# A change to a kernel

A Trainium2 kernel in raw Bass. Each change is traced through the code before it is run; then its result is given, and at the end why.

## The inputs

From the reference program:

~~~python
kernel_name = 'mk_adj_preln_d1_adj_r2_326f29'
_drawn_inputs = setup_inputs
def setup_inputs(seed: int=0):
    np.random.seed(seed)
    _w = jnp.asarray
    def _rec_inputs():
        import jax
        import jax.numpy as jnp
        _gk = jax.random.key(seed)
        x = -0.0006058 + 1.001 * jax.random.normal(jax.random.fold_in(_gk, 1), (4096, 128), jnp.float32)
        _w = (1.0 + jnp.arange(4096, dtype=jnp.float32)) ** (-0.5)
        _w = _w / _w.mean()
        _pij = jnp.clip(0.00390625 * _w[:, None] * _w[None, :], 0.0, 1.0)
        _a = jax.random.uniform(jax.random.fold_in(_gk, 2), (4096, 4096)) < _pij
        adj = _a.astype(jnp.int32)
        return (x, adj)
    x, adj = _rec_inputs()
    def _L0_gnn_setup():
        import jax, jax.numpy as jnp
        import numpy as np
        N, F = (4000, 128)
        NEG_SLOPE = 0.2
        key = jax.random.key(seed)
        k1, k2, k3, k4, k5, k6, k7 = jax.random.split(key, 7)
        node_embeddings = jax.random.normal(k1, (N, F), dtype=jnp.float32)
        adj_matrix = jax.random.randint(k2, (N, N), 0, 2, dtype=jnp.int32)
        s = 1.0 / np.sqrt(F)
        W_w = jax.random.uniform(k3, (F, F), dtype=jnp.float32, minval=-s, maxval=s)
        W_b = jax.random.uniform(k4, (F,), dtype=jnp.float32, minval=-s, maxval=s)
        s2 = 1.0 / np.sqrt(2 * F)
        a_src = jax.random.uniform(k5, (F,), dtype=jnp.float32, minval=-s2, maxval=s2)
        a_dst = jax.random.uniform(k6, (F,), dtype=jnp.float32, minval=-s2, maxval=s2)
        a_b = jax.random.uniform(k7, (), dtype=jnp.float32, minval=-s2, maxval=s2)
        return {'node_embeddings': node_embeddings, 'adj_matrix': adj_matrix, 'W_w': W_w, 'W_b': W_b, 'a_src': a_src, 'a_dst': a_dst, 'a_b': a_b}
    _L0_gnn_all = _L0_gnn_setup()
    _L0_gnn_in = {k: v for k, v in _L0_gnn_all.items() if k in ('W_w', 'W_b', 'a_src', 'a_dst', 'a_b')}
    del _L0_gnn_all
    return {'x': x, 'adj': adj, 'L0_gnn_W_w': _L0_gnn_in['W_w'], 'L0_gnn_W_b': _L0_gnn_in['W_b'], 'L0_gnn_a_src': _L0_gnn_in['a_src'], 'L0_gnn_a_dst': _L0_gnn_in['a_dst'], 'L0_gnn_a_b': _L0_gnn_in['a_b']}
def setup_inputs(seed=0):
    import zlib
    import numpy as np
    out = dict(_drawn_inputs(seed))
    spreads = {}
    factors = {'L0_gnn_a_src': 8.0, 'L0_gnn_a_dst': 5.812}
    for name, (base, spread) in spreads.items():
        noise = np.random.default_rng([zlib.crc32(name.encode()), seed]).standard_normal(out[name].shape)
        drawn = base * np.exp(spread * noise) if base else spread * noise
        out[name] = jnp.asarray(drawn.astype(out[name].dtype))
    for name, factor in factors.items():
        out[name] = (out[name] * factor).astype(out[name].dtype)
    return out
~~~

## The kernel

This version passes the check below.

~~~python
from contextlib import ExitStack
import concourse.bass as bass
from concourse import mybir
def graph_attention_kernel(nc, x, adj, W_w, W_b, a_src, a_dst, a_b, ident_in, out):
    f32, f16, f8 = mybir.dt.float32, mybir.dt.float16, mybir.dt.float8e4
    i32, u32 = mybir.dt.int32, mybir.dt.uint32
    ALU = mybir.AluOpType
    ACT = mybir.ActivationFunctionType
    AX = mybir.AxisListType
    N, F = x.shape
    P = 128
    Q, C, B, K = 4, 8, 32, 4
    TILES = N // P
    EPS, SLOPE = 1e-5, 0.2
    ONE = 2.0 ** 14
    H_NORM = float(F) ** 0.5 * 1.001
    MASKED = -3e38
    RING = 4
    LEAD = RING - 1
    SPREAD = 10.0
    ACT_SIGNS = (1, 2)
    PAD = F + 1
    EDGE = 0x38383838
    x_v = x.rearrange("(q c b k) f -> q b c (k f)", q=Q, c=C, b=B, k=K)
    adj_q = adj.rearrange("(s c a k) (q j) -> c k s q a j", s=Q, c=C, a=B, k=K, q=Q)
    adj_rows = adj.rearrange("(q c b k) j -> c k q b j", q=Q, c=C, b=B, k=K)
    out_rows = out.rearrange("(q c b k) f -> c k q b f", q=Q, c=C, b=B, k=K)
    ctx = ExitStack()
    with ctx:
        def sb(name, shape, dt=f32):
            return ctx.enter_context(nc.sbuf_tensor(name, shape, dt))
        def sem(name):
            return ctx.enter_context(nc.semaphore(name))
        x_sb = sb("x_sb", [P, TILES, F])
        xn = sb("xn", [P, TILES, F])
        AT = sb("AT", [P, 2, C, 512], u32)
        hT = AT[:, 1].bitcast(f32).rearrange("p c i -> p (c i)")
        raw = sb("raw", [P, RING, 2, 1024], i32)
        adj8 = sb("adj8", [P, RING, 2048], f8)
        lo_mask = sb("lo_mask", [P, RING, 512], u32)
        hi_mask = sb("hi_mask", [P, RING, 512], u32)
        BD = sb("BD", [P, TILES, 2, 2, PAD], f16)
        nt_col = sb("nt_col", [P, TILES])
        B_col = sb("B_col", [P, TILES])
        D_col = sb("D_col", [P, TILES])
        A_col = sb("A_col", [P, TILES])
        C_col = sb("C_col", [P, TILES])
        red = sb("red", [P, 3])
        v3 = sb("v3", [3, 4])
        glob = sb("glob", [P, 4])
        ga = sb("ga", [P, 2, 2 * PAD])
        acc = sb("acc", [P, 2, 2 * PAD])
        tot = sb("tot", [P, 2, PAD + 1])
        attn = sb("attn", [P, 2, F])
        res = sb("res", [P, 2, F])
        H = sb("H", [P, TILES, F + 1])
        W_sb = sb("W_sb", [F, F])
        Ws = sb("Ws", [F, F])
        WsT = sb("WsT", [F, F])
        ident = sb("ident", [P, P])
        ones = sb("ones", [P, P])
        diag_b = sb("diag_b", [P, P])
        diag_e = sb("diag_e", [P, P])
        b_bc = sb("b_bc", [P, F])
        e_bc = sb("e_bc", [P, F])
        w_st = sb("w_st", [F, 2])
        w_src_bc = sb("w_src_bc", [F, P])
        w_dst_bc = sb("w_dst_bc", [F, P])
        bias_bc = sb("bias_bc", [F, P])
        junk = sb("junk", [F, F])
        b_col = sb("b_col", [F, 1])
        a_cols = sb("a_cols", [F, 2])
        ab_bc = sb("ab_bc", [P, 1])
        c_st = sb("c_st", [P, 2])
        vec = sb("vec", [P, 16])
        stats = sb("stats", [P, TILES, 6])
        mean = sb("mean", [P, TILES])
        var = sb("var", [P, TILES])
        rstd = sb("rstd", [P, TILES])
        tmp = sb("tmp", [P, TILES])
        s_col = sb("s_col", [P, TILES])
        t_col = sb("t_col", [P, TILES])
        s_bc = sb("s_bc", [P, N])
        flag = sb("flag", [P, 4], i32)
        t_bc = s_bc
        g_adj = raw[:, 0:2].rearrange("p r s j -> p (r s j)")
        g_pen = AT[:, 0].bitcast(f32).rearrange("p c i -> p (c i)")
        g_e = xn.rearrange("p t f -> p (t f)")
        g_pt = lo_mask[:, 0:2].bitcast(f32).rearrange("p r (k i) -> p r k i", k=K)
        g_max = sb("g_max", [P, 2])
        g_den = sb("g_den", [P, 1])
        g_out = sb("g_out", [P, F])
        ps = ctx.enter_context(nc.psum_tensor("ps", [P, 8, 512], f32))
        small_in = sem("small_in")
        x_in = [sem(f"x_in{i}") for i in range(4)]
        ssq_ready = sem("ssq_ready")
        scaled_ready = sem("scaled_ready")
        weights_in_psum = sem("weights_in_psum")
        weights_ready = sem("weights_ready")
        var_ready = sem("var_ready")
        std_ready = sem("std_ready")
        xn_ready = sem("xn_ready")
        xnT_in_psum = sem("xnT_in_psum")
        hT_ready = sem("hT_ready")
        H_in_psum = sem("H_in_psum")
        H_ready = sem("H_ready")
        st_ready = sem("st_ready")
        tbc_in_psum = sem("tbc_in_psum")
        tbc_ready = sem("tbc_ready")
        dve_order = sem("dve_order")
        act_gate = sem("act_gate")
        pe_gate = sem("pe_gate")
        sbc_in_psum = sem("sbc_in_psum")
        sbc_ready = sem("sbc_ready")
        red_ready = sem("red_ready")
        red_in_psum = sem("red_in_psum")
        v3_ready = sem("v3_ready")
        glob_in_psum = sem("glob_in_psum")
        glob_ready = sem("glob_ready")
        flag_ready = sem("flag_ready")
        factors_ready = sem("factors_ready")
        tables_hi_ready = sem("tables_hi_ready")
        raw_in = [sem(f"raw_in{i}") for i in range(RING)]
        raw_converted = sem("raw_converted")
        halves_turned = sem("halves_turned")
        act_signs = sem("act_signs")
        dve_signs = sem("dve_signs")
        lo_masks = sem("lo_masks")
        masks_ready = sem("masks_ready")
        steps_used = sem("steps_used")
        group_done = sem("group_done")
        ga_ready = sem("ga_ready")
        banks_free = sem("banks_free")
        evict_order = sem("evict_order")
        attn_ready = sem("attn_ready")
        res_ready = sem("res_ready")
        res_stored = [sem(f"res_stored{i}") for i in range(2)]
        g_adj_in = sem("g_adj_in")
        g_adj_free = sem("g_adj_free")
        g_e_ready = sem("g_e_ready")
        g_p_ready = sem("g_p_ready")
        g_pT_in_psum = sem("g_pT_in_psum")
        g_pT_ready = sem("g_pT_ready")
        g_pt_used = sem("g_pt_used")
        g_out_ready = sem("g_out_ready")
        g_out_stored = sem("g_out_stored")
        block = ctx.enter_context(nc.Block())
        @block.sync
        def _(sp):
            sp.dma_start(W_sb[:], W_w[:, :]).then_inc(small_in, 16)
            sp.dma_start(ident[:], ident_in[:, :]).then_inc(small_in, 16)
            sp.dma_start(b_col[:], W_b.rearrange("(f o) -> f o", o=1)).then_inc(small_in, 16)
            sp.dma_start(a_cols[:, 0:1], a_src.rearrange("(f o) -> f o", o=1)).then_inc(small_in, 16)
            sp.dma_start(a_cols[:, 1:2], a_dst.rearrange("(f o) -> f o", o=1)).then_inc(small_in, 16)
            sp.dma_start(ab_bc[:], a_b[0:1, 0:1].partition_broadcast(P)).then_inc(small_in, 16)
            for i in range(4):
                for c in (2 * i, 2 * i + 1):
                    sp.dma_start(x_sb[:, K * c:K * c + K, :].rearrange("p k f -> p (k f)"),
                                 x_v[:, :, c, :]).then_inc(x_in[i], 16)
            def load(h, c, k, pair):
                for i in range(2):
                    sp.dma_start(raw[:, h % RING, i, :], adj_q[c, k, 2 * pair + i]).then_inc(raw_in[h % RING], 16)
            for h in range(8 + RING):
                if h >= RING:
                    sp.wait_ge(raw_converted, h - RING + 1)
                load(h, h // 8, h % 8 // 2, h % 2)
            sp.wait_ge(flag_ready, 1)
            fast = sp.value_load(flag[0:1, 0:1], min_val=0, max_val=1)
            with sp.If(fast == 1):
                for i in range(2):
                    sp.sem_inc(res_stored[i], 16)
                def store(m):
                    for k in range(K):
                        sp.wait_ge(res_ready, 4 * m + (k + 3))
                        sp.dma_start(out_rows[m, k], res[:, k % 2, :]).then_inc(res_stored[k % 2], 16)
                def loads(m, r0, r1):
                    for r in range(r0, r1):
                        sp.wait_ge(raw_converted, 8 * m + (r - RING + 1))
                        load(r, m + r // 8, r % 8 // 2, r % 2)
                loads(0, 8 + RING, 19)
                with sp.Fori(0, C - 3) as m:
                    store(m)
                    loads(m, 19, 27)
                store(C - 3)
                loads(C - 3, 19, 24)
                store(C - 2)
                store(C - 1)
                for i in range(2):
                    sp.wait_ge(res_stored[i], 16 + 16 * TILES // 2)
            with sp.Else():
                for i in range(RING):
                    sp.wait_ge(raw_in[i], 32 * 3)
                sp.sem_inc(g_out_stored, 16)
                with sp.Fori(0, C) as c:
                    for k in range(K):
                        t = c * K + k
                        sp.wait_ge(g_adj_free, t + 1)
                        sp.dma_start(g_adj[:], adj_rows[c, k]).then_inc(g_adj_in, 16)
                        sp.wait_ge(g_out_ready, t + 2)
                        sp.dma_start(out_rows[c, k], g_out[:]).then_inc(g_out_stored, 16)
                sp.wait_ge(g_out_stored, 16 * TILES + 16)
        @block.scalar
        def _(act):
            act.wait_ge(small_in, 96)
            nc.scalar.activation(junk[:], W_sb[:], ACT.Square, accum_out=vec[:, 0:1]).then_inc(ssq_ready, 1)
            act.wait_ge(ssq_ready, 1)
            nc.scalar.activation(vec[:, 1:2], vec[:, 0:1], ACT.Sqrt).then_inc(ssq_ready, 1)
            def convert(h, at):
                act.wait_ge(raw_in[at % RING], (h // RING if isinstance(h, int) else h) * 32 + 32)
                if at >= RING:
                    act.wait_ge(halves_turned, at - RING + 1)
                nc.scalar.activation(adj8[:, at % RING, :], raw[:, at % RING].rearrange("p s j -> p (s j)"),
                                     ACT.Sign, saturate=False).then_inc(raw_converted, 1)
            for h in range(3):
                convert(h, h)
            act.wait_ge(var_ready, 1)
            nc.scalar.activation(rstd[:], var[:], ACT.Sqrt).then_inc(std_ready, 1)
            for g in range(8):
                act.wait_ge(xnT_in_psum, g + 1)
                nc.scalar.activation(hT[:, 512 * g:512 * g + 512], ps[:, g % 2, :], ACT.Relu).then_inc(hT_ready, 1)
                if g % 2:
                    convert(3 + g // 2, 3 + g // 2)
            convert(7, 7)
            act.wait_ge(flag_ready, 1)
            fast = act.value_load(flag[0:1, 0:1], min_val=0, max_val=1)
            with act.If(fast == 1):
                nc.scalar.activation(B_col[:], t_col[:], ACT.Exp, bias=glob[:, 0:1])
                nc.scalar.activation(D_col[:], t_col[:], ACT.Exp, bias=glob[:, 1:2], scale=SLOPE)
                nc.scalar.activation(A_col[:], A_col[:], ACT.Exp)
                nc.scalar.activation(C_col[:], C_col[:], ACT.Exp).then_inc(factors_ready, 1)
                act.wait_ge(weights_ready, 2)
                def sbc(g):
                    act.wait_ge(sbc_in_psum, g + 1)
                    nc.scalar.activation(s_bc[:, 512 * g:512 * g + 512], ps[:, 4 + g % 2, :], ACT.Identity,
                                         bias=c_st[:, 0:1]).then_inc(sbc_ready, 1)
                for g in range(8):
                    sbc(g)
                def tables_hi(c):
                    for t in range(K * c, K * c + K):
                        nc.scalar.activation(BD[:, t, 0, 0, :], H[:, t, :], ACT.Copy, scale=B_col[:, t:t + 1])
                        last = nc.scalar.activation(BD[:, t, 1, 0, :], H[:, t, :], ACT.Copy,
                                                    scale=D_col[:, t:t + 1])
                    last.then_inc(tables_hi_ready, 1)
                def step(m, r, build=False, turn=True):
                    c, ss = r % 8, m + r // 8
                    if build:
                        tables_hi(c)
                    if turn:
                        act.wait_ge(raw_in[r % RING], m * 64 + (32 * (r // RING) + 96))
                        act.wait_ge(halves_turned, 8 * m + (r + 5))
                        act.sem_inc(act_gate, 1)
                        nc.scalar.activation(adj8[:, r % RING, :], raw[:, r % RING].rearrange("p s j -> p (s j)"),
                                             ACT.Sign, saturate=False).then_inc(raw_converted, 1)
                    act.wait_ge(steps_used, 8 * m + (r + 1))
                    act.sem_inc(act_gate, 1)
                    signs = lo_mask[:, r % RING].bitcast(mybir.dt.int8).rearrange("p (i k) -> p k i", k=K)
                    for k in range(ACT_SIGNS[c % 2]):
                        last = nc.scalar.activation(signs[:, k], s_bc[:, bass.ds(ss * 512, 512)], ACT.Sign,
                                                    bias=t_col[:, K * c + k:K * c + k + 1])
                    last.then_inc(act_signs, 1)
                def evict(m):
                    for k in range(K):
                        if k < K - 1:
                            act.wait_ge(group_done, 3 * m + (k + 1))
                        else:
                            act.wait_ge(steps_used, 8 * m + (8 + RING))
                        act.wait_ge(banks_free, 4 * m + (k + 3))
                        act.sem_inc(act_gate, 1)
                        nc.scalar.activation(ga[:, k % 2, :], ps[:, k, 0:2 * PAD], ACT.Copy,
                                             scale=A_col[:, bass.ds(4 * m + k, 1)]).then_inc(ga_ready, 1)
                act.wait_ge(factors_ready, 1)
                act.wait_ge(H_ready, 8)
                act.wait_ge(sbc_ready, 8)
                for r in range(LEAD):
                    step(0, r, build=True)
                for r in range(LEAD, LEAD + 8):
                    step(0, r, build=r < 8)
                evict(0)
                with act.Fori(1, C - 2) as m:
                    for r in range(LEAD, LEAD + 8):
                        step(m, r)
                    evict(m)
                for r in range(LEAD, LEAD + 8):
                    step(C - 2, r, turn=r < 8)
                evict(C - 2)
                for r in range(LEAD, 8):
                    step(C - 1, r, turn=False)
                evict(C - 1)
            with act.Else():
                act.wait_ge(weights_ready, 2)
                for g in range(8):
                    act.wait_ge(tbc_in_psum, g + 1)
                    nc.scalar.activation(t_bc[:, 512 * g:512 * g + 512], ps[:, 4 + g % 2, :], ACT.Identity,
                                         bias=c_st[:, 1:2]).then_inc(tbc_ready, 1)
                with act.Fori(0, TILES) as t:
                    act.wait_ge(g_e_ready, t + 1)
                    nc.scalar.activation(g_e[:, :], g_e[:, :], ACT.Exp, bias=g_max[:, 1:2]).then_inc(g_p_ready, 1)
                    for g in range(8):
                        act.wait_ge(g_pT_in_psum, t * 8 + g + 1)
                        if g >= 2:
                            act.wait_ge(g_pt_used, t * 8 + (g + 7))
                        nc.scalar.copy(g_pt[:, g % 2], ps[:, g % 2, :].rearrange("p (a b) -> p a b", a=4)
                                       ).then_inc(g_pT_ready, 1)
        @block.vector
        def _(dve):
            order = [0]
            def link(ins):
                order[0] += 1
                ins.then_inc(dve_order, 1)
                dve.wait_ge(dve_order, order[0])
            V = nc.vector
            at_v = AT[:].rearrange("p x c (k q a) -> p x k q c a", k=K, q=Q)
            def turn(parity, r):
                for i in range(2):
                    last = V.transpose(at_v[:, parity, r // 2, 2 * (r % 2) + i],
                                       adj8[:, r % RING, 1024 * i:1024 * i + 1024].bitcast(u32)
                                       .rearrange("p (c b) -> p c b", c=C))
                last.then_inc(halves_turned, 1)
            V.memset(ones[:], 1.0)
            V.memset(red[:], 0.0)
            link(V.memset(H[:, :, F:F + 1], ONE))
            dve.wait_ge(small_in, 96)
            link(V.scalar_tensor_tensor(out=vec[:, 2:3], in0=b_col[:], scalar=-1.0, in1=b_col[:],
                                        op0=ALU.mult, op1=ALU.max))
            dve.wait_ge(ssq_ready, 2)
            link(V.scalar_tensor_tensor(out=vec[:, 3:4], in0=vec[:, 1:2], scalar=H_NORM, in1=vec[:, 2:3],
                                        op0=ALU.mult, op1=ALU.add))
            link(V.tensor_scalar(vec[:, 3:4], vec[:, 3:4], 1e-15, 1e37, ALU.max, ALU.min))
            link(V.tensor_scalar(vec[:, 4:5].bitcast(i32), vec[:, 3:4].bitcast(i32), 0x7F800000, None,
                                 ALU.bitwise_and))
            link(V.reciprocal(vec[:, 5:6], vec[:, 4:5]))
            link(V.tensor_scalar(vec[:, 5:6], vec[:, 5:6], ONE, None, ALU.mult))
            link(V.tensor_scalar(vec[:, 6:7], b_col[:], vec[:, 5:6], None, ALU.mult))
            V.tensor_scalar(Ws[:], W_sb[:], vec[:, 5:6], None, ALU.mult)
            V.tensor_scalar(diag_b[:], ident[:], vec[:, 6:7], None, ALU.mult)
            V.tensor_scalar(diag_e[:], ident[:], vec[:, 4:5], None, ALU.mult)
            V.tensor_scalar(bias_bc[:], ones[:], b_col[:], None, ALU.mult).then_inc(scaled_ready, 1)
            dve.wait_ge(weights_in_psum, 1)
            V.tensor_copy(WsT[:], ps[:, 7, 0:128])
            V.tensor_copy(b_bc[:], ps[:, 7, 128:256])
            V.tensor_copy(e_bc[:], ps[:, 7, 256:384])
            V.tensor_scalar(c_st[:, 0:1], ps[:, 7, 386:387], ab_bc[:], None, ALU.add)
            V.tensor_copy(c_st[:, 1:2], ps[:, 7, 387:388])
            V.tensor_copy(w_st[:], ps[:, 7, 384:386]).then_inc(weights_ready, 1)
            dve.wait_ge(weights_ready, 1)
            V.tensor_scalar(w_src_bc[:], ones[:], w_st[:, 0:1], None, ALU.mult)
            V.tensor_scalar(w_dst_bc[:], ones[:], w_st[:, 1:2], None, ALU.mult).then_inc(weights_ready, 1)
            for i in range(4):
                dve.wait_ge(x_in[i], 32)
                for t in range(8 * i, 8 * i + 8):
                    last = V.bn_stats(stats[:, t, :], x_sb[:, t, :])
            link(last)
            link(V.tensor_tensor(mean[:], stats[:, :, 1], stats[:, :, 4], ALU.add))
            link(V.tensor_tensor(tmp[:], stats[:, :, 1], stats[:, :, 4], ALU.subtract))
            link(V.tensor_scalar(mean[:], mean[:], 0.5, None, ALU.mult))
            link(V.tensor_tensor(tmp[:], tmp[:], tmp[:], ALU.mult))
            link(V.tensor_tensor(var[:], stats[:, :, 2], stats[:, :, 5], ALU.add))
            link(V.tensor_scalar(var[:], var[:], 1.0 / F, EPS, ALU.mult, ALU.add))
            V.scalar_tensor_tensor(out=var[:], in0=tmp[:], scalar=0.25, in1=var[:],
                                   op0=ALU.mult, op1=ALU.add).then_inc(var_ready, 1)
            dve.wait_ge(std_ready, 1)
            link(V.reciprocal(rstd[:], rstd[:]))
            link(V.tensor_tensor(tmp[:], rstd[:], rstd[:], ALU.mult))
            link(V.tensor_tensor(tmp[:], tmp[:], var[:], ALU.mult))
            link(V.tensor_scalar(tmp[:], tmp[:], -0.5, 1.5, ALU.mult, ALU.add))
            link(V.tensor_tensor(rstd[:], rstd[:], tmp[:], ALU.mult))
            for g in range(8):
                for t in range(4 * g, 4 * g + 4):
                    last = V.tensor_scalar(xn[:, t, :], x_sb[:, t, :], mean[:, t:t + 1], rstd[:, t:t + 1],
                                           ALU.subtract, ALU.mult)
                last.then_inc(xn_ready, 1)
                if g < 3:
                    dve.wait_ge(raw_converted, g + 1)
                    turn(0, g)
            for g in range(8):
                dve.wait_ge(H_in_psum, g + 1)
                V.tensor_tensor(H[:, 4 * g:4 * g + 4, 0:F], ps[:, 2 + g % 2, :].rearrange("p (a f) -> p a f", a=4),
                                b_bc[:].unsqueeze(1).to_broadcast([P, 4, F]), ALU.add).then_inc(H_ready, 1)
                if g % 2:
                    dve.wait_ge(raw_converted, 4 + g // 2)
                    turn(0, 3 + g // 2)
            st = ps[:, 6, 0:2 * TILES].rearrange("p (t s) -> p t s", s=2)
            V.tensor_scalar(s_col[:], st[:, :, 0], c_st[:, 0:1], None, ALU.add)
            V.tensor_scalar(t_col[:], st[:, :, 1], c_st[:, 1:2], None, ALU.add).then_inc(st_ready, 1)
            dve.wait_ge(st_ready, 1)
            V.tensor_copy(red[:, 2:3], vec[:, 3:4])
            V.tensor_reduce(red[:, 0:1], t_col[:], AX.X, ALU.max)
            link(V.tensor_scalar(nt_col[:], t_col[:], -1.0, None, ALU.mult))
            V.tensor_reduce(red[:, 1:2], nt_col[:], AX.X, ALU.max).then_inc(red_ready, 1)
            dve.wait_ge(red_in_psum, 1)
            link(V.tensor_reduce(v3[:, 0:1], ps[0:3, 7, 0:128], AX.X, ALU.max))
            V.tensor_scalar(v3[:, 1:4], ident[0:3, 0:3], v3[:, 0:1], None, ALU.mult).then_inc(v3_ready, 1)
            dve.wait_ge(glob_in_psum, 1)
            link(V.tensor_copy(glob[:, 1:4], ps[:, 7, 0:3]))
            V.tensor_scalar(A_col[:], s_col[:], glob[:, 1:2], 0.8, ALU.add, ALU.mult)
            link(V.tensor_tensor(glob[:, 0:1], glob[:, 1:2], glob[:, 2:3], ALU.add))
            V.tensor_scalar(glob[:, 0:1], glob[:, 0:1], SPREAD, None, ALU.is_le)
            link(V.tensor_scalar(glob[:, 3:4], glob[:, 3:4], 1e15, None, ALU.is_le))
            V.tensor_tensor(flag[:, 0:1], glob[:, 0:1], glob[:, 3:4], ALU.mult)
            link(V.tensor_scalar(C_col[:], A_col[:], -1.0, 0.0, ALU.mult, ALU.min))
            V.tensor_scalar(A_col[:], A_col[:], 0.0, None, ALU.min)
            V.tensor_scalar(glob[:, 0:1], glob[:, 1:2], -1.0, None, ALU.mult)
            link(V.tensor_scalar(glob[:, 1:2], glob[:, 1:2], -SLOPE, None, ALU.mult))
            dve.wait_ge(raw_converted, 8)
            turn(0, 7)
            dve.sem_inc(flag_ready, 1)
            fast = dve.value_load(flag[0:1, 0:1], min_val=0, max_val=1)
            with dve.If(fast == 1):
                dve.sem_inc(banks_free, 4)
                def tables_lo(c):
                    dve.wait_ge(tables_hi_ready, c + 1)
                    for t in range(K * c, K * c + K):
                        for part, col in ((0, B_col), (1, D_col)):
                            V.scalar_tensor_tensor(out=BD[:, t, part, 1, :], in0=H[:, t, :], scalar=col[:, t:t + 1],
                                                   in1=BD[:, t, part, 0, :], op0=ALU.mult, op1=ALU.subtract)
                def step(m, parity, r, build=False, turned=True):
                    c, ss = r % 8, m + r // 8
                    dve.wait_ge(steps_used, 8 * m + (r + 1))
                    signs = lo_mask[:, r % RING].bitcast(mybir.dt.uint8).rearrange("p (i k) -> p k i", k=K)
                    for k in range(ACT_SIGNS[c % 2], K):
                        last = V.tensor_scalar(signs[:, k], s_bc[:, bass.ds(ss * 512, 512)],
                                               nt_col[:, K * c + k:K * c + k + 1], float(EDGE & 255), ALU.is_lt, ALU.mult)
                    last.then_inc(dve_signs, 1)
                    if turned:
                        if r == 8:
                            dve.wait_ge(masks_ready, 8 * m + 8)
                        dve.wait_ge(raw_converted, 8 * m + (r + 9))
                        turn((parity + r // 8 + 1) % 2, r % 8)
                    if build:
                        tables_lo(c)
                    dve.wait_ge(dve_signs, 8 * m + (r + 1))
                    dve.wait_ge(act_signs, 8 * m + (r + 1))
                    if c == 0:
                        dve.wait_ge(halves_turned, 8 * ss + 8)
                    adjT = AT[:, (parity + r // 8) % 2, c, :]
                    V.scalar_tensor_tensor(out=lo_mask[:, r % RING], in0=adjT, scalar=EDGE, in1=lo_mask[:, r % RING],
                                           op0=ALU.bitwise_and, op1=ALU.bitwise_and).then_inc(lo_masks, 1)
                    dve.wait_ge(lo_masks, 8 * m + (r + 1))
                    V.scalar_tensor_tensor(out=hi_mask[:, r % RING], in0=adjT, scalar=EDGE, in1=lo_mask[:, r % RING],
                                           op0=ALU.bitwise_and, op1=ALU.bitwise_xor).then_inc(masks_ready, 1)
                def evict(m):
                    for k in range(K):
                        dve.wait_ge(ga_ready, 4 * m + (k + 1))
                        V.scalar_tensor_tensor(out=acc[:, k % 2, :], in0=ps[:, 4 + k, 0:2 * PAD],
                                               scalar=C_col[:, bass.ds(4 * m + k, 1)], in1=ga[:, k % 2, :],
                                               op0=ALU.mult, op1=ALU.add).then_inc(banks_free, 1)
                        dve.wait_ge(banks_free, 4 * m + (k + 5))
                        V.tensor_tensor(tot[:, k % 2, 0:PAD], acc[:, k % 2, 0:PAD], acc[:, k % 2, PAD:2 * PAD],
                                        ALU.add).then_inc(evict_order, 1)
                        dve.wait_ge(evict_order, 8 * m + (2 * k + 1))
                        V.reciprocal(tot[:, k % 2, PAD:PAD + 1], tot[:, k % 2, F:F + 1]).then_inc(evict_order, 1)
                        dve.wait_ge(evict_order, 8 * m + (2 * k + 2))
                        dve.wait_ge(res_ready, 4 * m + (k + 1))
                        V.scalar_tensor_tensor(out=attn[:, k % 2, :], in0=tot[:, k % 2, 0:F],
                                               scalar=tot[:, k % 2, PAD:PAD + 1], in1=e_bc[:],
                                               op0=ALU.mult, op1=ALU.mult).then_inc(attn_ready, 1)
                dve.wait_ge(sbc_ready, 8)
                dve.wait_ge(factors_ready, 1)
                for r in range(LEAD):
                    step(0, 0, r, build=True)
                for r in range(LEAD, LEAD + 8):
                    step(0, 0, r, build=r < 8)
                evict(0)
                with dve.Fori(0, (C - 4) // 2) as pair:
                    for odd in (1, 0):
                        m = 2 * pair + (2 - odd)
                        for r in range(LEAD, LEAD + 8):
                            step(m, odd, r)
                        evict(m)
                for m in (C - 3, C - 2):
                    for r in range(LEAD, LEAD + 8):
                        step(m, m % 2, r, turned=m < C - 2 or r < 8)
                    evict(m)
                for r in range(LEAD, 8):
                    step(C - 1, 1, r, turned=False)
                evict(C - 1)
            with dve.Else():
                dve.wait_ge(st_ready, 1)
                dve.wait_ge(tbc_ready, 8)
                pen_v = g_pen[:].rearrange("p (c k q b) -> p q c b k", c=C, k=K, q=Q)
                adj_v = g_adj[:].rearrange("p (q c b k) -> p q c b k", q=Q, c=C, b=B)
                base = order[0]
                LINKS = 6
                dve.sem_inc(g_adj_free, 1)
                dve.sem_inc(g_out_ready, 1)
                with dve.Fori(0, TILES) as t:
                    step = [0]
                    def glink(ins):
                        step[0] += 1
                        ins.then_inc(dve_order, 1)
                        dve.wait_ge(dve_order, t * LINKS + (base + step[0]))
                    dve.wait_ge(g_adj_in, t * 16 + 16)
                    for q in range(Q):
                        last = V.tensor_scalar(pen_v[:, q], adj_v[:, q], 0.0, MASKED, ALU.is_equal, ALU.mult)
                    last.then_inc(g_adj_free, 1)
                    dve.wait_ge(g_pt_used, t * 8 + 8)
                    glink(V.tensor_scalar(g_e[:, :], t_bc[:], s_col[:, bass.ds(t, 1)], None, ALU.add))
                    glink(V.scalar_tensor_tensor(out=g_e[:, :], in0=g_e[:, :], scalar=SLOPE, in1=g_e[:, :],
                                                 op0=ALU.mult, op1=ALU.max))
                    glink(V.tensor_tensor(g_e[:, :], g_e[:, :], g_pen[:], ALU.add))
                    glink(V.tensor_reduce(g_max[:, 0:1], g_e[:, :], AX.X, ALU.max))
                    V.tensor_scalar(g_max[:, 1:2], g_max[:, 0:1], -1e38, -1.0, ALU.max, ALU.mult).then_inc(g_e_ready, 1)
                    dve.wait_ge(g_pt_used, t * 8 + 16)
                    glink(V.reciprocal(g_den[:], ps[:, 2, F:F + 1]))
                    dve.wait_ge(g_out_stored, t * 16 + 16)
                    glink(V.scalar_tensor_tensor(out=g_out[:], in0=ps[:, 2, 0:F], scalar=g_den[:], in1=e_bc[:],
                                                 op0=ALU.mult, op1=ALU.mult))
                    V.tensor_tensor(g_out[:], g_out[:], x_sb[:, bass.ds(t, 1), :].rearrange("p o f -> p (o f)"),
                                    ALU.add).then_inc(g_out_ready, 1)
        @block.gpsimd
        def _(pool):
            pool.wait_ge(flag_ready, 1)
            fast = pool.value_load(flag[0:1, 0:1], min_val=0, max_val=1)
            with pool.If(fast == 1):
                pool.sem_inc(res_ready, 2)
                with pool.Fori(0, C) as m:
                    for k in range(K):
                        pool.wait_ge(attn_ready, 4 * m + (k + 1))
                        pool.wait_ge(res_stored[k % 2], m * 32 + (16 * (k // 2) + 16))
                        nc.gpsimd.tensor_tensor(res[:, k % 2, :], attn[:, k % 2, :],
                                                x_sb[:, bass.ds(4 * m + k, 1), :].rearrange("p o f -> p (o f)"),
                                                ALU.add).then_inc(res_ready, 1)
        @block.tensor
        def _(pe):
            T = nc.tensor
            pe.wait_ge(small_in, 96)
            pe.wait_ge(scaled_ready, 1)
            T.transpose(ps[:, 7, 0:128], Ws[:], ident[:])
            T.matmul(ps[:, 7, 128:256], ones[:], diag_b[:], start=True, stop=True)
            T.matmul(ps[:, 7, 256:384], ones[:], diag_e[:], start=True, stop=True)
            T.matmul(ps[:, 7, 384:386], W_sb[:], a_cols[:], start=True, stop=True)
            T.matmul(ps[:, 7, 386:388], bias_bc[:], a_cols[:], start=True, stop=True).then_inc(weights_in_psum, 1)
            def project(g):
                if g == 0:
                    pe.wait_ge(weights_ready, 2)
                pe.wait_ge(hT_ready, g + 1)
                if g >= 2:
                    pe.wait_ge(H_ready, g - 1)
                for t in range(4 * g, 4 * g + 4):
                    tile = hT[:, P * t:P * t + P]
                    T.matmul(ps[:, 6, 2 * t:2 * t + 2], tile, w_st[:], start=True, stop=True)
                    last = T.matmul(ps[:, 2 + g % 2, P * (t % 4):P * (t % 4) + P], tile, WsT[:],
                                    start=True, stop=True)
                last.then_inc(H_in_psum, 1)
                return last
            for g in range(8):
                pe.wait_ge(xn_ready, g + 1)
                if g >= 2:
                    pe.wait_ge(hT_ready, g - 1)
                for a in range(4):
                    last = T.transpose(ps[:, g % 2, P * a:P * a + P], xn[:, 4 * g + a, :], ident[:])
                last.then_inc(xnT_in_psum, 1)
                if g >= 1:
                    project(g - 1)
            project(7)
            pe.wait_ge(red_ready, 1)
            T.transpose(ps[0:3, 7, 0:128], red[:], ident[:]).then_inc(red_in_psum, 1)
            pe.wait_ge(v3_ready, 1)
            T.matmul(ps[:, 7, 0:3], ones[0:3, :], v3[:, 1:4], start=True, stop=True).then_inc(glob_in_psum, 1)
            pe.wait_ge(flag_ready, 1)
            fast = pe.value_load(flag[0:1, 0:1], min_val=0, max_val=1)
            with pe.If(fast == 1):
                for g in range(8):
                    if g >= 2:
                        pe.wait_ge(sbc_ready, g - 1)
                    T.matmul(ps[:, 4 + g % 2, :], w_src_bc[:], hT[:, 512 * g:512 * g + 512],
                             start=True, stop=True).then_inc(sbc_in_psum, 1)
                pe.wait_ge(sbc_ready, 8)
                pe.sem_inc(steps_used, RING)
                tables = BD[:].rearrange("p t x y f -> p t x (y f)")
                with pe.Fori(0, C) as ss:
                    for c in range(C):
                        pe.wait_ge(masks_ready, 8 * ss + (c + 1))
                        pe.sem_inc(pe_gate, 1)
                        los = lo_mask[:, c % RING].bitcast(f8).rearrange("p (i k) -> p k i", k=K)
                        his = hi_mask[:, c % RING].bitcast(f8).rearrange("p (i k) -> p k i", k=K)
                        for g in range(K):
                            if c == 0:
                                pe.wait_ge(banks_free, 4 * ss + (g + 1))
                                pe.sem_inc(pe_gate, 1)
                            for k in range(K):
                                first, final = c == 0 and k == 0, c == C - 1 and k == K - 1
                                T.matmul(ps[:, g, 0:2 * PAD], his[:, k, P * g:P * g + P], tables[:, K * c + k, 0],
                                         start=first, stop=final)
                                last = T.matmul(ps[:, 4 + g, 0:2 * PAD], los[:, k, P * g:P * g + P],
                                                tables[:, K * c + k, 1], start=first, stop=final)
                            if c == C - 1 and g < K - 1:
                                last.then_inc(group_done, 1)
                        last.then_inc(steps_used, 1)
            with pe.Else():
                for g in range(8):
                    if g >= 2:
                        pe.wait_ge(tbc_ready, g - 1)
                    T.matmul(ps[:, 4 + g % 2, :], w_dst_bc[:], hT[:, 512 * g:512 * g + 512],
                             start=True, stop=True).then_inc(tbc_in_psum, 1)
                pe.wait_ge(H_ready, 8)
                pe.sem_inc(g_pt_used, 8)
                with pe.Fori(0, TILES) as t:
                    pe.wait_ge(g_p_ready, t + 1)
                    for g in range(9):
                        if g < 8:
                            if g >= 2:
                                pe.wait_ge(g_pT_ready, t * 8 + g - 1)
                            for k in range(K):
                                last = T.transpose(ps[:, g % 2, P * k:P * k + P], g_e[:, P * (K * g + k):P * (K * g + k) + P], ident[:])
                            last.then_inc(g_pT_in_psum, 1)
                        if g >= 1:
                            pe.wait_ge(g_pT_ready, t * 8 + g)
                            if g == 1:
                                pe.wait_ge(g_out_ready, t + 1)
                            for k in range(K):
                                last = T.matmul(ps[:, 2, 0:F + 1], g_pt[:, (g - 1) % 2, k], H[:, 4 * (g - 1) + k, :],
                                                start=(g == 1 and k == 0), stop=(g == 8 and k == K - 1))
                            last.then_inc(g_pt_used, 1)
_INS = ['x', 'adj', 'L0_gnn_W_w', 'L0_gnn_W_b', 'L0_gnn_a_src', 'L0_gnn_a_dst', 'L0_gnn_a_b']
def kernel(**inputs):
    import numpy as _np
    import concourse.bacc as _bacc
    from concourse import mybir as _mybir
    from concourse.bass_utils import run_bass_kernel_spmd as _run
    nc = _bacc.Bacc("TRN2", target_bir_lowering=False, num_devices=1)
    arrays, args = {}, []
    for name in _INS + ['identity']:
        a = _np.eye(128, dtype=_np.float32) if name == 'identity' else _np.ascontiguousarray(inputs[name])
        if a.ndim == 0 or a.shape == (1,):
            a = a.reshape(1, 1)
        arrays[f"in_{name}"] = a
        args.append(nc.dram_tensor(f"in_{name}", a.shape, _mybir.dt.from_np(a.dtype), kind="ExternalInput").ap())
    shape = inputs['x'].shape
    args.append(nc.dram_tensor("out_0", shape, _mybir.dt.float32, kind="ExternalOutput").ap())
    graph_attention_kernel(nc, *args)
    r = _run(nc, [arrays], core_ids=[0])
    return r.results[0]["out_0"]
~~~

## The check

Each version is built for the chip and then run in the instruction-level simulator with its race detector on. The run must end, and the outputs must be finite and agree with the reference within bounds. A version can fail by a data race, a semaphore race, a deadlock, NaN or inf, wrong values, a read of memory that it has not written, or a refusal by the build. The simulator fills memory that was never written with NaN and refuses most reads of bytes that still belong to an earlier tile.

## Change 1, to the kernel above

~~~diff
--- before.py
+++ after.py
@@ -17,7 +17,7 @@
     MASKED = -3e38
     RING = 4
     LEAD = RING - 1
-    SPREAD = 10.0
+    SPREAD = 1.0
     ACT_SIGNS = (1, 2)
     PAD = F + 1
     EDGE = 0x38383838
~~~

### Trace

1. The single hunk sets `SPREAD` from 10.0 to 1.0. Its only use is `V.tensor_scalar(glob[:, 0:1], glob[:, 0:1], SPREAD, None, ALU.is_le)`, which feeds `flag[:, 0:1]` and so the `If(fast == 1)`/`Else` choice on all five engines.

2. What is compared? `red` holds max t and max(-t), and `glob[:, 0:1] = glob[:, 1:2] + glob[:, 2:3]` is max t - min t over 4096 nodes.

3. How large is the spread? t = relu(xn)·(W^T a_dst) + const. `a_dst` is uniform in ±1/16 times 5.812: variance 0.363²/3 = 0.044. W has variance (1/128)/3 = 0.0026. Each `w_st` entry of the `a_dst` column has variance 128·0.044·0.0026 = 0.0147. The range over 4096 samples is about 7 std, near 5.7: under 10, over 1. The flag goes from 1 to 0, and the `Else` arms, not exercised before, now run.

4. Loads before the branch. SP issues h = 0..11; h = 11 waits `raw_converted >= 8`, met by `convert(7, 7)`. Each slot receives 3 loads of 32, so `wait_ge(raw_in[i], 32 * 3)` is met, and `g_adj` (`raw[:, 0:2]`) is overwritten only after these land. ACT reads of raw ended at `raw_converted` = 8.

5. `g_pen` is `AT[:, 0]`, last written by `turn(0, 7)`. `dve.sem_inc(flag_ready, 1)` follows that without a completion wait. The `pen_v` writes wait `g_adj_in >= 16`, whose chain starts at `flag_ready` and `dve.sem_inc(g_adj_free, 1)`, both standalone increments. The Trainium skill, page PSUM — Partial Sum Buffer, states that the VectorE queue is strict FIFO but that a trailing sequencer increment is no completion signal. `turn(0, 7)` writes k = 3, q = 2, 3 as u32, the same bytes `pen_v` rewrites. This is a same-engine write after write with no wait on `halves_turned >= 8`; `tbc_ready >= 8` does not depend on it either. A data race report is possible here.

6. t_bc. PE banks 4/5 wait `tbc_ready >= g - 1`; ACT waits `tbc_in_psum >= g + 1`. `hT` was complete through `project(7)`. Ordered.

7. `g_adj` loop. SP at t waits `g_adj_free >= t + 1` (seed 1, +1 per trip). DVE waits `g_adj_in >= 16t + 16`. SP stores at `g_out_ready >= t + 2`, and DVE rewrites `g_out` after `g_out_stored >= 16t + 16`. One DMA in flight per semaphore. The final 528 equals 16 + 32·16.

8. `glink`: four calls before the exp, two after, equal to `LINKS = 6`. The `g_pen` read is preceded only by links on later instructions: `glink(1)` and `glink(2)` complete after `pen_v` writes in the FIFO queue. `g_pt_used >= 8t + 8` holds `g_e` until trip t-1's last matmul, behind its transposes.

9. PE/ACT loop. t = 0: transposes g = 2 wait `g_pT_ready >= 1` (copy 0 out of bank 0). Copy g = 2 waits `g_pt_used >= 9`, matmul group 0 done after seed 8. Copy g = 7 waits 8t + 14, group 5 done. Copies g = 0, 1 of trip t follow `g_e_ready`, which follows `g_pt_used >= 8t + 8`. Transposes into banks 0/1 at trip t follow PE's wait `g_pT_ready >= 8(t-1) + 8`. Bank 2: `g_out_ready >= t + 1` follows DVE's reads; DVE reads at 8t + 16. t = 31 needs 264 = 8 + 256. No cycle.

10. Layout. `adj_v` splits node j as (q c b k); `pen_v` stores it at (c k q b), which is tile c·4+k, partition q·32+b, matching `x_sb`, `hT` and `H`. Rows `adj_rows[c, k]` match tile t. `g_pt` is 1024 u32 split k = 4, giving i = 256 from "p r (k i)" over 512 per slot: per slot 512 = 4·128, so `[P, 2, 4, 128]`; correct. The output is Σp·H/(Σp·ONE)·e with H scaled ONE/e: right.

11. Empty rows. Mean of (1+i)^-0.5 is about 2·64/4096 = 0.031, so the smallest w is 0.0156/0.031 = 0.5. Expected degree is 0.0039·4096·0.5 = 8; P(empty) is e^-8 = 3e-4, decaying to e^-11 at mid rows. Summed over rows, about 0.3 empty rows are expected. For an empty row, g_e = -3e38, the bias is +1e38, exp(-2e38) = 0, and the reciprocal of 0 gives inf, then NaN. The fast arm also divides by a zero total on such a row and passed, so these inputs hold no empty row, or NaN would already have failed it.

12. Weighing. Counts, layout and numerics of the slow arm close. The one open point is the write to `AT[:, 0]` after `turn(0, 7)`, same engine, in a FIFO queue, with a full DMA between; a report is possible, not certain. The riskiest cross-engine access, the DMA onto `raw[:, 0:2]`, is closed by `sp.wait_ge(raw_in[i], 32 * 3)`. The forecast is a narrow pass, with a data race as the alternative.

Verdict before the run: it passes the check (chance of passing: 62 in 100).

### Result

The version failed with a data race.

~~~text
RaceCondition: Single-core race (core 0)
WRITE(AT) without proper synchronization with prior op WRITE(AT) which is DVE instruction #139, but this WRITE is only synchronized with DVE instructions through #138.
Prior Instruction I-1188 : DVE StreamTranspose wait:S[raw_converted]>=8 out=[dt.uint32@AT_set+448:[[8192, 128], [512, 8], [1, 32]]] in=[dt.uint32@adj8_set+1536:[[2048, 128], [1, 256]]] 
Current Instruction I-2233 : DVE TensorScalarPtr out=[dt.float32@AT_set+64:[[8192, 128], [512, 8], [1, 32], [128, 4]]] in=[dt.int32@raw_set+2048:[[8192, 128], [1, 1024]], 0, -300000000000000000000000000000000000000] op0=AluOpType.is_equal reverse0=False op1=AluOpType.mult reverse1=False apply_transpose=False is_tensor_scalar_addr=False is_scalar_tensor_tensor=False is_tensor_tensor_scan=False negate_second_output=False 
~~~

## Trying a fix

Step 5 found this fault: I-1188 is the second transpose of `turn(0, 7)`, I-2233 the `pen_v` write for `q` = 1, on overlapping bytes of `AT`. The `Else` arm must supply a wait for all eight `halves_turned` increments before its loop.

~~~diff
--- before.py
+++ after.py
@@ -478,4 +478,5 @@
                 dve.wait_ge(st_ready, 1)
                 dve.wait_ge(tbc_ready, 8)
+                dve.wait_ge(halves_turned, 8)
                 pen_v = g_pen[:].rearrange("p (c k q b) -> p q c b k", c=C, k=K, q=Q)
                 adj_v = g_adj[:].rearrange("p (q c b k) -> p q c b k", q=Q, c=C, b=B)
~~~

Turns 0 to 7 give exactly eight `halves_turned` increments before the branch, so the wait is met and covers DVE instruction #139; no later increment occurs in the `Else` arm. Later `g_pen` accesses, `g_e`, `g_den` and `g_out` are covered by `glink` or by cross-engine waits. The remaining risk is a second fault in an arm that has not yet run to its end, such as a wrong value, so a pass is likely. Chance of passing: 84 in 100.

The patched version passed the check.

The run confirms that the wait removes the report and that the `Else` arm then passes; the patched version was not run on a chip. It cures the fault. The wait stands before `dve.sem_inc(g_adj_free, 1)`, so the first `g_adj` load also starts only after the last transposes. Two readings in the cause are false. "the second transpose" is the first: `AT` offset 448 = 3·128 + 2·32. "for `q` = 1" is `q` = 2: `raw` offset 2048 = 2·1024.

## Why change 1 failed

The message supplies the rule: two DVE writes to the same bytes need synchronization, and queue order did not count. At `SPREAD = 10.0` the arm was not taken, and the fast arm waits `halves_turned >= 8 * ss + 8` before reading `adjT`.

Chip harm is unsettled: the Trainium skill, "PSUM — Partial Sum Buffer", calls the VectorE queue strict FIFO, and "VectorE: DVE Perf Modes" shows same-engine stale data for read-after-write between consecutive ops.

The trace in hindsight. Step 5 found the pair: "a same-engine write after write with no wait on `halves_turned >= 8`". Step 12 then discounted it: "same engine, in a FIFO queue, with a full DMA between; a report is possible, not certain". It let queue order and elapsed time weigh as ordering for the check. The DMA adds no edge, since step 5 had already shown its chain starts at standalone increments. The kernel's habit of `link` and of waiting on its own `halves_turned` and `lo_masks` showed DVE ordered against DVE by semaphore. A missing edge on a path that step 3 had shown these inputs take deserved a forecast of failure by a data race.

Step 10's "i = 256" is a slip: 512 / 4 = 128, as the step then states. The pass of the patched version showed no second fault in the arm, which bears out step 12 on the DMA onto `raw[:, 0:2]`.

To carry over. When a threshold change moves execution into an untaken `Else` arm, list each aliased buffer it writes (`g_pen` on `AT[:, 0]`) and look for a wait on an increment attached to the last read or write of its bytes on each engine or, where that access is a compute instruction, to a later compute instruction of that engine, or, for the writing engine's own compute, for an explicit drain. Here same-engine order, a standalone `sem_inc` and an intervening DMA did not satisfy the race detector.
